# A change to a kernel

A Trainium2 kernel in raw Bass. Each change is traced through the code before it is run; then its result is given, and at the end why.

## The inputs

From the reference program:

~~~python
kernel_name = 'mk_gnn_ffn_d2_gnn_r8_9b8a14'
~~~

The reference program's inputs, by name, type and shape:

~~~text
x: float32 [1250, 512]
src: int32 [40000]
dst: int32 [40000]
L0_gnn_Ws_self: float32 [3, 512, 512]
L0_gnn_Ws_neigh: float32 [3, 512, 512]
L0_gnn_bs: float32 [3, 512]
L0_ffn_gate_w: float32 [16, 512]
L0_ffn_expert_bias: float32 [16]
L0_ffn_shared_gate_up: float32 [1024, 512]
L0_ffn_shared_down: float32 [512, 512]
L0_ffn_expert_gate_up: float32 [16, 1024, 512]
L0_ffn_expert_down: float32 [16, 512, 512]
L1_gnn_norm1_g: float32 [512]
L1_gnn_norm1_b: float32 [512]
L1_gnn_norm2_g: float32 [512]
L1_gnn_norm2_b: float32 [512]
L1_gnn_W_conv: float32 [512, 512]
L1_gnn_b_conv: float32 [512]
L1_gnn_Wq: float32 [512, 512]
L1_gnn_Wk: float32 [512, 512]
L1_gnn_Wv: float32 [512, 512]
L1_gnn_Wo: float32 [512, 512]
L1_gnn_proj: float32 [256, 64]
L1_ffn_input_patterns: float32 [256, 512]
L1_ffn_process_input_weights: float32 [1024, 256]
L1_ffn_process_values: float32 [1024, 256]
L1_ffn_output_input_weights: float32 [256, 256]
L1_ffn_output_patterns: float32 [256, 512]
~~~

## The kernel

This version passes the check below. Parts that the changes do not touch are left out, as marked.

~~~python
from contextlib import ExitStack
import concourse.bass as bass
import concourse.mybir as mybir
F32 = mybir.dt.float32
F32R = mybir.dt.float32r
BF16 = mybir.dt.bfloat16
FP16 = mybir.dt.float16
I32 = mybir.dt.int32
U32 = mybir.dt.uint32
ALU = mybir.AluOpType
ACT = mybir.ActivationFunctionType
AX = mybir.AxisListType
N_TOK, D = 1250, 512
TP = 125
NT = N_TOK // TP
KD = D // 128
TOK_CHUNKS = [(0, 418), (418, 416), (834, 416)]
N_EDGES = 40000
ECH = N_EDGES // TP
RUN = 4
RUNS = ECH // RUN
WIN = 40
KEYS = NT * WIN
PASSES = -(-N_TOK // WIN)
FAR = 4096.0
EXACT = 256.0
TILE_MUL, TILE_SHIFT = 8389, 20
STATIC_RUNS = RUNS - 1
STEPS = 104
N_GNN = 3
NORM_EPS = 1e-5
N_EXP, TOP_K, D_FF = 16, 3, 512
HF = D_FF // 2
SLOTS = 128
UNIT = 32
PER_BLOCK = SLOTS // UNIT
MAX_UNITS = (N_TOK * TOP_K + N_EXP * (UNIT - 1)) // UNIT
DUMMY = MAX_UNITS
UNITS = MAX_UNITS + 2 * PER_BLOCK
N_SLOTS = UNITS * UNIT
FILL_FROM = N_SLOTS - 6 * SLOTS
N_TURNS = N_EXP + 2
W_UP = KD * 2 * D_FF
HEADS, DH, M_FEAT, N_DENSE = 8, 64, 256, 256
DENSE_TILES = -(-N_DENSE // TP)
K_EPS = 1e-6
N_PROC, D_PV, K_PROC = 1024, 256, 128
REPLACED = -3.0e38
GUESS = 1.17 / (N_PROC * 0.39894)
AIM = K_PROC - 8
SLOPE = 1.17 * N_PROC * 0.2059
class Count:
    def __init__(self):
        self.n = 0
    def up(self):
        self.n += 1
        return 1
def build(nc, a):
    with ExitStack() as ctx:
        def sb(name, shape, dt=F32):
            return ctx.enter_context(nc.sbuf_tensor("sb_" + name, shape, dt))[:]
        def sem(name):
            return ctx.enter_context(nc.semaphore(name))
        def sb_twice(name, shape):
            with nc.sbuf_tensor("sb_" + name, shape, F32) as plain:
                first = plain[:]
            return first, sb(name + "_r", shape, F32R)
        x_res = sb("x_res", [TP, NT, D])
        A_ROW = 1260
        a_reg = sb("a_reg", [128, NT * A_ROW])
        adj = a_reg[0:TP].rearrange("p (s n) -> p s n", s=NT)
        adj_hi = a_reg[0:TP].bitcast(BF16).rearrange("p (s n h) -> p s n h", s=NT, h=2)[:, :, :, 1]
        htok, htok_r = sb_twice("htok", [TP, NT, D])
        htok_flat = htok.rearrange("p t n -> p (t n)")
        hT_conv, hT_conv_r = sb_twice("hT_conv", [128, KD * N_TOK + KD * D])
        hT = hT_conv[:, 0:KD * N_TOK].rearrange("p (k n) -> p k n", k=KD)
        w_conv = hT_conv[:, KD * N_TOK:].rearrange("p (k n) -> p k n", k=KD)
        z_reg, z_reg_r = sb_twice("z_reg", [128, NT * D])
        w_reg, w_reg_r = sb_twice("w_reg", [128, 2, 6 * 1024])
        w_conv_flat = w_conv.rearrange("p k n -> p (k n)")
        blk = sb("blk", [128, 3584])
        ident = sb("ident", [128, 128])
        inv_deg = sb("inv_deg", [TP, NT])
        stats = sb("stats", [TP, NT, 6])
        mv = sb("mv", [TP, NT, 2])
        rstd = sb("rstd", [TP, NT])
        eps = sb("eps", [128, 1])
        zeros = sb("zeros", [1, 2], BF16)
        minus_exact = sb("minus_exact", [128, 1])
        z_last = sb("z_last", [TP, D], F32R)
        lo_sum = sb("lo_sum", [TP, NT + 1])
        lo_flag = sb("lo_flag", [1, 1], I32)
        ones_tp = sb("ones_tp", [TP, 1])
        ones_tp_b = sb("ones_tp_b", [TP, 1], BF16)
        reach = sb("reach", [RUNS, 2])
        widest = sb("widest", [TP, 2])
        more_i = sb("more_i", [TP, 1], I32)
        base_i = sb("base_i", [1, RUNS + 1], I32)
        turn_i = sb("turn_i", [1, PASSES], I32)
        win_at = sb("win_at", [TP, 3])
        win_key = sb("win_key", [TP, 3, RUN])
        gate_w = sb("gate_w", [128, KD, N_EXP])
        bias16 = sb("bias16", [TP, N_EXP])
        gating = sb("gating", [TP, NT, TOP_K])
        slot_i = sb("slot_i", [TP, TOP_K, NT], I32)
        list_i = sb("list_i", [TP, NT, TOP_K], I32)
        tok_id = sb("tok_id", [TP, NT], I32)
        picked = sb("picked", [TP, NT, N_EXP], BF16)
        before = sb("before", [TP, TP], BF16)
        ones_b = sb("ones_b", [TP, 128], BF16)
        n_unit_i = sb("n_unit_i", [128, N_EXP], I32)
        n_unit_f = sb("n_unit_f", [128, N_EXP])
        base_f = sb("base_f", [128, N_EXP])
        one16 = sb("one16", [128, N_EXP])
        sil, sil_r = sb_twice("sil", [128, 2, 418])
        n1 = sb("n1", [128, 2, KD])
        psum = ctx.enter_context(nc.psum_tensor("psum", [128, 8, 512], F32))
        rows_dram = nc.dram_tensor("rows", [N_TOK, D], F32).ap()
        list_dram = nc.dram_tensor("slot_tokens", [N_SLOTS, 1], I32).ap()
        outs_dram = nc.dram_tensor("slot_outs", [N_SLOTS, D], F32).ap()
        x_dram = a["x"].rearrange("(t p) d -> p t d", p=TP)
        o_dram = a["out"].rearrange("(t p) d -> t p d", p=TP)
        src_i = z_reg[0:TP, 0:ECH].bitcast(I32)
        dst_i = z_reg[0:TP, ECH:2 * ECH].bitcast(I32)
        tile_i = z_reg[0:TP, 2 * ECH:3 * ECH].bitcast(I32)
        def by_run(v):
            return v.rearrange("p (r j) -> p r j", j=RUN)
        dst_f, neg_lo, key0, key, gap = (blk[0:TP, 1536 + n * ECH:1536 + (n + 1) * ECH] for n in range(5))
        sq_lo = [blk[0:TP, 3136 + n * 188:3136 + (n + 1) * 188].bitcast(BF16)[:, 0:3 * TP].rearrange(
            "p (j n) -> p j n", j=3) for n in range(2)]
        sil_flat = sil.rearrange("p h n -> p (h n)")
# ... lines 132 to 137 left out
        first_dst, base = (w_conv_flat[0:TP, 1600 + n * RUNS:1600 + (n + 1) * RUNS] for n in range(2))
# ... lines 139 to 143 left out
        TAIL = D - KD * TP
        self_tail = w_conv_flat[0:TP, 1928:1928 + NT * TAIL].rearrange("p (t n) -> p t n", t=NT)
        deg_row = blk[0:1, 1536:1536 + N_TOK]
        above = [v[0:TP].bitcast(BF16)[:, 0:N_TOK] for v in (w_conv_flat[:, 0:625], blk[:, 2800:3425])]
        w_flat = w_reg.rearrange("p s n -> p (s n)")
        w_gnn = w_flat.rearrange("p (m k n) -> p m k n", m=6, k=KD)
# ... lines 150 to 153 left out
        HALF_T = NT // 2
        z_hi_rows = [z_reg_r[0:TP, i * D:(i + 1) * D] for i in range(NT)]
        z_lo_rows = [htok_r[:, i, :] for i in range(NT)]
        count_ring = [hT_conv_r[0:TP, KD * N_TOK + n * HALF_T * TP:KD * N_TOK + (n + 1) * HALF_T * TP] for n in range(3)]
        rt = blk[0:TP, 16:16 + 2400]
        zero_list = blk[:, 2600:2600 + N_SLOTS // 128].bitcast(I32)
        zero_rows = blk[:, 2660:3172]
        def small(n, w=N_EXP * NT):
            return rt[:, n * w:(n + 1) * w]
        def by_tile(v):
            return v.rearrange("p (t n) -> p t n", t=NT)
        aff, score, hot, prod = (by_tile(small(n)) for n in (0, 1, 2, 3))
        ones_hot = [by_tile(small(4 + k)) for k in range(TOP_K)]
        exp_iota, rank = by_tile(small(7)), by_tile(small(8))
        top8 = small(9)[:, 0:8 * NT].rearrange("p (t n) -> p t n", t=NT)
        top8_i = small(10)[:, 0:8 * NT].bitcast(U32).rearrange("p (t n) -> p t n", t=NT)
        top8_f = small(11)[:, 0:8 * NT].rearrange("p (t n) -> p t n", t=NT)
        sel_aff = small(12)[:, 0:TOP_K * NT].rearrange("p (t n) -> p t n", t=NT)
        denom = small(12)[:, 40:40 + NT]
        slot_f = small(13)[:, 0:TOP_K * NT].rearrange("p (t n) -> p t n", t=NT)
        unit_i = small(14)[:, 0:TOP_K * NT].bitcast(I32).rearrange("p (t n) -> p t n", t=NT)
        unit_f = small(14)[:, 40:40 + TOP_K * NT].rearrange("p (t n) -> p t n", t=NT)
        logits_t = htok_flat[0:N_EXP, 0:N_TOK]
        hid_s = z_reg[:, 0:KD * N_TOK].rearrange("p (k n) -> p k n", k=KD)
        work = htok_flat[0:1, 1536:]
        vals = work[:, 0:4 * N_EXP].rearrange("p (v n) -> p v n", v=4)
        NUMBER, WHOLE, REST, FIRST = range(4)
        kinds = work[:, 64:96].rearrange("p (a n) -> p a n", a=2)
        kind_scan = work[:, 96:128].rearrange("p (a n) -> p a n", a=2)
        places = work[:, 128:160].rearrange("p (a n) -> p a n", a=2)
        at_turn = work[:, 160:160 + 2 * N_TURNS * N_EXP].rearrange("p (t n) -> p t n", n=N_EXP)
        turn_vals = work[:, 736:736 + 8 * N_TURNS * N_EXP].rearrange("p (t v n) -> p t v n", v=4, n=N_EXP)
        turn_iota = work[:, 3040:3040 + N_TURNS]
        whole_i = work[:, 3060:3076].bitcast(I32)
        pairs_i = work[:, 3076:3077].bitcast(I32)
        in_pairs, blocks_in, blocks_to, to_need = (work[:, 3080 + n * N_TURNS:3080 + (n + 1) * N_TURNS] for n in range(4))
        T_A, T_B = 0, N_TURNS
        T_VALUE, T_BLOCK, T_NEED, T_PAIRS, T_TURNS, T_END = (
            2 * N_TURNS, 8 * N_TURNS, 9 * N_TURNS, 10 * N_TURNS, 10 * N_TURNS + 1, 10 * N_TURNS + 2)
        TAB = T_END + 1
        tab_f = work[:, 3200:3200 + TAB]
        turns_f = tab_f[:, 0:8 * N_TURNS].rearrange("p (v t) -> p v t", v=4)
        tab_i = blk[0:1, 3230:3230 + TAB].bitcast(I32)
        shared_steps = [(o, w, f) for o, w in TOK_CHUNKS for f in range(KD)]
        xg = blk[:, 0:512]
        xgT = blk[:, 512:1024].rearrange("p (k n) -> p k n", k=KD)
        hid = blk[:, 1024:1536]
        hidT = blk[:, 1536:2048].rearrange("p (k n) -> p k n", k=KD)
        silg = blk[:, 2048:2560].rearrange("p (h n) -> p h n", h=2)
        y_blk = blk[:, 2560:3072]
        idx_all = blk[:, 3072:3072 + UNITS - PER_BLOCK + 1].bitcast(I32)
        idx = blk[:, 3220:3221].bitcast(I32)
        LAST_SLOT = 2
        a_slots = (1, 0)
        def expert_slot(slot):
            return w_reg[:, slot, :] if slot < LAST_SLOT else hT_conv[:, 0:6 * 1024]
        def expert_views(slot):
            w = expert_slot(slot)
            return (w[:, 0:W_UP].rearrange("p (k n) -> p k n", k=KD),
                    w[:, W_UP:].rearrange("p (k n) -> p k n", k=KD))
        ring = z_reg[0:TP, :].rearrange("p (r n) -> p r n", n=D)
        w_q, w_k, w_v = (w_reg[:, 1, n * 2048:(n + 1) * 2048].rearrange("p (k n) -> p k n", k=KD) for n in range(3))
        w_o = w_reg[:, 0, 0:2048].rearrange("p (k n) -> p k n", k=KD)
        rows3 = blk[0:TP, 0:1536].rearrange("p (m d) -> p m d", d=D)
        attn = blk[:, 1536:2560].rearrange("p (t d) -> p t d", d=D)
        projT = blk[:, 2560:2816]
        kv = blk[:, 2816:3076].rearrange("p (r m d) -> p r m d", r=2, m=2)
        mean_w = blk[0:TP, 3076:3201]
        half = blk[:, 3202:3204]
        s3 = blk[:, 3204:3584]
# ... lines 224 to 254 left out
        w_op = w_reg[:, 0, 5120:6144].rearrange("p (k n) -> p k n", k=2)
        actsT = z_reg[:, 0:2 * N_TOK].rearrange("p (k n) -> p k n", k=2)
        acts = a_reg[0:TP, 0:NT * N_PROC].rearrange("p (t n) -> p t n", n=N_PROC)
        wexp = [a_reg[0:TP, 10240:11264], a_reg[0:TP, 11264:12288], htok_flat[:, 4096:5120]]
# ... lines 259 to 285 left out
        v_own, g_own = (sem(n) for n in ("vector_own", "pool_own"))
        edge_pool, edge_vec, dst_turned, runs_spread = (
            sem(n) for n in ("edge_pool", "edge_vec", "dst_turned", "runs_spread"))
        IDENT, IOTAS, WIN_IOTA, TURNS, A_ZERO = 2, 4, 5, 7, 8
# ... lines 290 to 303 left out
        TOK_IOTAS, TURN_IOTA, BEFORE = 2, 3, 5
        LOGITS_TURNED, RANKS = 4, 5
        AFF = 4
        FILLS, ONES, PICKED, RANK_READ, SLOT, LIST, TABLE = 2, 4, 5, 6, 9, 10, 11
# ... lines 308 to 318 left out
        XN_COEF = KD + 1
        DIAG_MM, KM_MM, KMAX_TURNED, K_BIAS_MM = 1, 9, 10, 11
        MEAN_W, HALF, V_ONES, DIAG, KM_READ, K_MAX8, K_DIAG, K_BIAS = 1, 4, 5, 6, 14, 15, 17, 19
        head_pe, head_vec, head_act = (sem("head_" + n) for n in ("pe", "vec", "act"))
        K_MM, Q_MM, KV_MM, QF_TURNED, ATT_MM, PER_HEAD_PE = 1, 2, 3, 4, 5, 5
        KF, Q_BIAS, QF, KV_IN, ATT, PER_HEAD_VEC = 1, 2, 3, 4, 6, 6
        KF_EXP, QF_EXP, QFT_IN, PER_HEAD_ACT = 2, 4, 5, 5
# ... lines 326 to 340 left out
        def group(e, out, pairs):
            for n, (l, r) in enumerate(pairs):
                ins = e.matmul(out, l, r, start=(n == 0), stop=(n == len(pairs) - 1))
            return ins
        def tile(i):
            return slice(i * TP, (i + 1) * TP)
        def vec_moments(e, n, i):
            e.bn_stats(stats[:, i, :], x_res[:, i, :]).then_inc(v_own, v.up())
            e.wait_ge(v_own, v.n)
            e.bn_aggr(mv[:, i, :], stats[:, i, :]).then_inc(ln_moments, 1)
        def act_std(e, n, i):
            e.wait_ge(ln_moments, n * NT + i + 1)
            e.activation(rstd[:, i:i + 1], mv[:, i, 1:2], ACT.Sqrt, bias=eps[0:TP, :]).then_inc(ln_std, 1)
        def vec_rstd(e, n, i):
            e.wait_ge(ln_std, n * NT + i + 1)
            e.reciprocal(rstd[:, i:i + 1], rstd[:, i:i + 1]).then_inc(v_own, v.up())
            rstd_step[i] = v.n
        def vec_normed(e, n, i, out):
            e.wait_ge(v_own, rstd_step[i])
            e.tensor_scalar(out, x_res[:, i, :], mv[:, i, 0:1], rstd[:, i:i + 1],
                            ALU.subtract, ALU.mult).then_inc(ln_out, 1)
        def pe_turn(e, src, b):
            for k in range(KD):
                ins = e.transpose(psum[:, b, k * TP:(k + 1) * TP], src[:, k * 128:(k + 1) * 128], ident[0:TP, 0:TP])
            ins.then_inc(turned, 1)
        def act_turned(e, i, b, func=None):
            view = psum[:, b, 0:KD * TP].rearrange("p (k n) -> p k n", k=KD)
            if func is None:
                e.copy(hT[:, :, tile(i)], view).then_inc(hT_in, 1)
            else:
                e.activation(hT[:, :, tile(i)], view, func).then_inc(hT_in, 1)
        def every(t, first, gap):
            i, rest = divmod(t - first, gap)
            return [i] if rest == 0 and 0 <= i < NT else []
        def z_bank(l, i):
            return 3 + i % 2 if l == 0 else (l * NT + i) % 3
        def self_view(i):
            return hT[0:TP, :, tile(i)]
        def counts_at(l, n):
            at = (count_ring if l < N_GNN else conv_ring)
            return at[n % len(at)].rearrange("p (s n) -> p s n", s=HALF_T)
        FIRST_LN, FIRST_Z = 4, 10
        def of_tiles(t, s, first=0, last=NT):
            return [first + t - s] if 0 <= t - s < last - first else []
        v, g_ = Count(), Count()
        rstd_step = {}
        Z_BEFORE, SUMS_IN_TURNS = 4, 6
        conv_work = [[("z", Z_BEFORE + 2 * t), ("z", Z_BEFORE + 2 * t + 1)] for t in range(3)]
        conv_work += [[("sum", t)] for t in range(SUMS_IN_TURNS)]
        STAT_TILES = [(0, 4), (4, 7), (7, 10)]
        def turn_of(e, turn):
            return e.bass.s_assert_within(
                turn, 0, PASSES - 1,
                skip_runtime_bounds_check_because="there are PASSES turns at most")
        def run_of(e, run):
            return e.bass.s_assert_within(
                run, 0, RUNS - 1,
                skip_runtime_bounds_check_because="the loop ends before RUNS")
        def unit_of(e, u):
            return e.bass.s_assert_within(
                u, 0, DUMMY + PER_BLOCK,
                skip_runtime_bounds_check_because="the experts' units are MAX_UNITS at most, and a dummy's behind them")
        def from_table(e, column, turn, low, high):
            return e.value_load(tab_i[0:1, bass.ds(turn + column, 1)], min_val=low, max_val=high)
        def number_of(e, kind, turn):
            return from_table(e, T_VALUE * NUMBER + kind, turn, 0, N_EXP - 1)
        def whole_of(e, turn):
            return from_table(e, T_VALUE * WHOLE + T_A, turn, 1, N_TOK // SLOTS)
        def rest_of(e, kind, turn):
            return from_table(e, T_VALUE * REST + kind, turn, 1, PER_BLOCK)
        def first_of(e, kind, turn):
            return from_table(e, T_VALUE * FIRST + kind, turn, 0, DUMMY)
        def block_at(e, turn):
            return from_table(e, T_BLOCK, turn, 0, N_SLOTS // UNIT + 2 * N_TURNS)
        def pairs_of(e):
            return e.value_load(tab_i[0:1, T_PAIRS:T_PAIRS + 1], min_val=1, max_val=N_EXP // 2)
        def turns_of(e):
            return (e.value_load(tab_i[0:1, T_TURNS:T_TURNS + 1], min_val=2, max_val=N_EXP),
                    e.value_load(tab_i[0:1, T_END:T_END + 1], min_val=3, max_val=N_TURNS - 1))
        def sync_weights(e, x, slot):
            w = expert_slot(slot)
            one = a["w_expert"][bass.ds(x, 1)].rearrange("o c p n -> p (o c) n")
            chunks = w.rearrange("p (c n) -> p c n", n=512)
            e.dma_start(chunks[:, 0:W_UP // 512], one[:, 0:W_UP // 512]).then_inc(ld_up[slot], 16)
            e.dma_start(chunks[:, W_UP // 512:], one[:, W_UP // 512:]).then_inc(ld_down[slot], 16)
        def sync(e):
# ... lines 427 to 452 left out
            with e.Fori(0, pairs) as pair:
                for j in range(2):
                    for kind, slot in ((T_A, a_slots[j]), (T_B, LAST_SLOT)):
                        x = number_of(e, kind, pair * 2 + j)
                        free = 2 * j + (2 if kind == T_B else 1)
# ... lines 458 to 471 left out
            e.dma_start(n1[:, 1, :], a["L1_gnn_norm1_b"]).then_inc(ld_proj, 16)
            e.wait_ge(take_added, TOP_K * NT)
            e.dma_start(w_conv_flat, a["L1_gnn_W_conv"]).then_inc(ld_wconv, 16)
            e.dma_start(w_reg[:, 0, 0:KD * D], a["w_last"][:, 0:KD * D]).then_inc(ld_wo, 16)
# ... lines 476 to 487 left out
        def pool_take(e, i):
            for k in range(TOP_K):
                n = i * TOP_K + k
                r = n % NT
                if n >= NT:
                    e.wait_ge(take_added, n - NT + 1)
                e.indirect_dma_start(
                    ring[:, r, :], None, outs_dram,
                    bass.IndirectOffsetOnAxis(ap=slot_i[:, k, i:i + 1], axis=0)).then_inc(ld_take[r], 16)
        def pool_gather(e, g, unit, rows):
            e.tensor_copy(idx, idx_all[:, bass.ds(unit_of(e, unit), 1)]).then_inc(s_col, 1)
            e.wait_ge(s_col, g + 1)
            e.sem_inc(s_pass, 1)
            e.indirect_dma_start(xg[0:rows], None, rows_dram,
                                 bass.IndirectOffsetOnAxis(ap=idx[0:rows], axis=0)).then_inc(s_row, 16)
        def pool_rest(e, rest, g, unit):
            with e.Fori(0, rest) as i:
                e.wait_ge(s_xt, g + i + 1)
                pool_gather(e, g + i, unit + i, UNIT)
        def gpsimd(e):
# ... lines 508 to 534 left out
            for i in range(NT):
                for k in range(TOP_K):
                    e.indirect_dma_start(
                        list_dram, bass.IndirectOffsetOnAxis(ap=list_i[:, i, k:k + 1], axis=0),
                        tok_id[:, i:i + 1], None).then_inc(list_scattered, 16)
            e.wait_ge(list_scattered, 16 * NT * TOP_K)
            for n in range(4):
                e.wait_ge(rows_stored[n], 16 * len(range(n, NT, 4)))
            e.wait_ge(outs_filled, 16)
            e.wait_ge(route_vec, TABLE)
            for j in range(PER_BLOCK):
                e.dma_start(idx_all[j * UNIT:(j + 1) * UNIT, :],
                            list_dram.rearrange("(p c) o -> p (c o)", p=UNIT)[:, j:j + UNITS - PER_BLOCK + 1]).then_inc(s_idx, 16)
            e.memset(xg, 0.0).then_inc(g_own, g_.up())
            turns, end = turns_of(e)
            e.wait_ge(g_own, g_.n)
            e.wait_ge(s_idx, 16 * PER_BLOCK)
            with e.Fori(0, turns) as turn:
                g, rest_b = block_at(e, turn), rest_of(e, T_B, turn)
# ... lines 554 to 581 left out
        def act_z_hi(e, l, i, b):
            e.wait_ge(z_mm, l * NT + i + 1)
            e.copy(z_hi_rows[i], psum[0:TP, b, :]).then_inc(z_hi, 1)
        def act_counts(e, l, i):
            for h in range(2):
                n = 2 * i + h
                before_it = n - (3 if l < N_GNN else 4)
                if before_it >= 0:
                    e.wait_ge(neigh_mm if before_it % 2 else half_mm, l * NT + before_it // 2 + 1)
                elif n == 0 and l > 0:
                    e.wait_ge(neigh_mm, l * NT)
                e.copy(counts_at(l, n), adj[:, h * HALF_T:(h + 1) * HALF_T, tile(i)]).then_inc(counts_in, 1)
        def act_self(e, i):
            e.wait_ge(self_mm, i + 1)
            e.copy(self_view(i), psum[0:TP, 5, 0:KD * TP].rearrange("p (k n) -> p k n", k=KD)).then_inc(self_in, 1)
            e.copy(self_tail[:, i, :], psum[0:TP, 5, KD * TP:D]).then_inc(self_in, 1)
        def act_silu(e, n):
            o, w, f = shared_steps[n]
            e.wait_ge(gate_mm, n + 1)
            if n >= 2:
                e.wait_ge(hid_s_ready, n - 1)
            e.activation(sil[:, n % 2, 0:w], psum[:, 2 + 2 * (n % 3), 0:w], ACT.Silu).then_inc(sil_ready, 1)
        def act_copy_rows(e, g):
            e.wait_ge(s_xt, g + 2)
            e.copy(xgT.rearrange("p k n -> p (k n)"), psum[:, 0, :]).then_inc(s_xe, 1)
        def act_block(e, g, unit):
            for h in range(2):
                e.wait_ge(s_gu, g * 2 + h + 1)
                e.activation(silg[:, h, :], psum[:, 1 + h, 0:HF], ACT.Silu).then_inc(s_sil, 1)
            act_copy_rows(e, g + 1)
            e.wait_ge(s_dn, g + 1)
            e.wait_ge(s_out, g * 16 + 16)
            e.copy(y_blk, psum[:, 5, :]).then_inc(s_y, 1)
            e.wait_ge(s_y, g + 2)
            e.dma_start(outs_dram[bass.ds(unit_of(e, unit) * UNIT, SLOTS), :], y_blk).then_inc(s_out, 16)
        def act_unit(e, g, unit):
            e.wait_ge(s_gu, g * 2 + 2)
            e.activation(silg[:, 0, 0:128], psum[:, 1, 0:128], ACT.Silu).then_inc(s_sil, 2)
            act_copy_rows(e, g + 1)
            e.wait_ge(s_dn, g + 1)
            e.wait_ge(s_out, g * 16 + 16)
            e.copy(y_blk[:, 0:128], psum[:, 5, 0:128]).then_inc(s_y, 1)
            e.wait_ge(s_y, g + 2)
            e.dma_start(outs_dram[bass.ds(unit_of(e, unit) * UNIT, UNIT), :].rearrange("t (c n) -> c t n", c=KD),
                        y_blk[:, 0:128]).then_inc(s_out, 16)
        def act_rest(e, rest, g, unit):
            with e.Fori(0, rest) as i:
                act_unit(e, g + i, unit + i)
        def act_projected(e, n):
            if n < 4:
                e.wait_ge(qkv_mm, n + 1)
                e.mul(qk[n // 2][:, 2 * (n % 2):2 * (n % 2) + 2, :].rearrange("p f n -> p (f n)"),
                      psum[:, n, :], scale).then_inc(qk_in, 1)
            else:
                e.wait_ge(qkv_mm, 6)
                e.copy(v_ext[:, n - 4, :, 0:DH],
                       psum[:, n, :].rearrange("p (h d) -> p h d", h=HEADS)).then_inc(v_in, 1)
# ... lines 639 to 653 left out
        def act_head_products(e, h):
            e.wait_ge(head_pe, PER_HEAD_PE * h + QF_TURNED)
            if h >= 1:
                e.wait_ge(head_pe, PER_HEAD_PE * (h - 1) + ATT_MM)
            e.copy(qfT.rearrange("p m n -> p (m n)"), psum[:, 5, :]).then_inc(head_act, 1)
        def scalar(e):
# ... lines 660 to 718 left out
            e.dma_start(outs_dram[FILL_FROM:, :].rearrange("(b p) d -> p b d", p=SLOTS),
                        zero_rows.unsqueeze(1).to_broadcast([128, (N_SLOTS - FILL_FROM) // SLOTS, D])).then_inc(outs_filled, 16)
            e.wait_ge(x_gnn, NT)
            for c, (o, w) in enumerate(TOK_CHUNKS):
# ... lines 723 to 766 left out
            e.wait_ge(prep_pe, DIAG_MM)
            e.wait_ge(take_added, TOP_K * NT)
            for i in range(Z_BEFORE):
                act_z_hi(e, 3, i, 6 + i % 2)
# ... lines 771 to 855 left out
        def vec_z(e, l, i, b, lo_rows):
            e.wait_ge(z_hi, l * NT + i + 1)
            e.tensor_tensor(lo_rows[i], psum[0:TP, b, :], z_hi_rows[i].bitcast(F32), ALU.subtract).then_inc(z_lo, 1)
        def vec_first_node_sum(e, i):
            row, cols = node_row[:, i % 2, :], KD * TP
            e.wait_ge(self_in, 2 * i + 2)
            e.wait_ge(neigh_mm, i + 1)
            e.wait_ge(turned, NT + i - 1 if i >= 2 else NT)
            e.scalar_tensor_tensor(row[:, 0:cols].rearrange("p (k n) -> p k n", k=KD),
                                   psum[0:TP, 5 + i % 2, 0:cols].rearrange("p (k n) -> p k n", k=KD),
                                   inv_deg[:, i:i + 1], self_view(i), ALU.mult, ALU.add).then_inc(bias_added, 1)
            e.scalar_tensor_tensor(row[:, cols:], psum[0:TP, 5 + i % 2, cols:], inv_deg[:, i:i + 1],
                                   self_tail[:, i, :], ALU.mult, ALU.add).then_inc(bias_added, 1)
            e.wait_ge(bias_added, 2 * i + 2)
            e.tensor_tensor(row, row, bias_rows[:, 0, :], ALU.add).then_inc(node_sum, 1)
# ... lines 871 to 883 left out
        def vec_hidden(e, n):
            o, w, f = shared_steps[n]
            e.wait_ge(sil_ready, n + 1)
            e.wait_ge(up_mm, n + 1)
            e.tensor_tensor(hid_s[:, f, o:o + w], sil[:, n % 2, 0:w], psum[:, 3 + 2 * (n % 3), 0:w],
                            ALU.mult).then_inc(hid_s_ready, 1)
        def vec_turn_values(e):
            e.tensor_scalar(kinds[:, 0, :], vals[:, WHOLE, :], 1.0, None, ALU.is_ge).then_inc(v_own, v.up())
            e.scalar_tensor_tensor(vals[:, REST, :], vals[:, WHOLE, :], -float(PER_BLOCK), n_unit_f[0:1], ALU.mult,
                                   ALU.add).then_inc(v_own, v.up())
            e.tensor_copy(vals[:, NUMBER, :], exp_iota[0:1, 0, :]).then_inc(v_own, v.up())
            e.wait_ge(v_own, v.n)
            e.scalar_tensor_tensor(kinds[:, 1, :], n_unit_f[0:1], 1.0, kinds[:, 0, :], ALU.is_ge,
# ... lines 897 to 915 left out
        def vec_table(e):
# ... lines 917 to 920 left out
            e.tensor_scalar(turns_f[:, WHOLE:REST + 1, :], turns_f[:, WHOLE:REST + 1, :], 1.0, None,
                            ALU.max).then_inc(v_own, v.up())
            e.tensor_scalar(turns_f[:, FIRST, :], turns_f[:, FIRST, :], float(DUMMY), None, ALU.add).then_inc(v_own, v.up())
            e.tensor_single_scalar(pairs_i, pairs_i, 1, ALU.arith_shift_right).then_inc(v_own, v.up())
            e.wait_ge(v_own, v.n)
# ... lines 926 to 932 left out
            e.scalar_tensor_tensor(tab_f[:, T_END:T_END + 1], two, 1.0, kind_scan[:, 1, N_EXP - 1:], ALU.add,
                                   ALU.max).then_inc(v_own, v.up())
            e.tensor_scalar(in_pairs, turn_iota, two, None, ALU.is_le).then_inc(v_own, v.up())
            e.tensor_scalar(to_need, turn_iota, two, 2.0, ALU.add, ALU.add).then_inc(v_own, v.up())
            e.wait_ge(v_own, v.n)
            e.tensor_tensor(blocks_in, blocks_in, in_pairs, ALU.mult).then_inc(v_own, v.up())
            e.scalar_tensor_tensor(tab_f[:, T_NEED:T_NEED + N_TURNS], turn_iota, 2.0, to_need, ALU.mult,
                                   ALU.min).then_inc(v_own, v.up())
            e.wait_ge(v_own, v.n)
            e.tensor_tensor(blocks_in, blocks_in, turns_f[:, REST, T_B:T_B + N_TURNS], ALU.add).then_inc(v_own, v.up())
# ... lines 943 to 949 left out
        def vec_block(e, g):
            for h in range(2):
                e.wait_ge(s_sil, g * 2 + h + 1)
                e.tensor_tensor(hid[:, h * HF:(h + 1) * HF], silg[:, h, :], psum[:, 1 + h, HF:2 * HF],
                                ALU.mult).then_inc(s_hid, 1)
                e.wait_ge(s_ht, g * 2 + h + 1)
                e.tensor_copy(hidT[:, 2 * h:2 * h + 2, :].rearrange("p k n -> p (k n)"),
                              psum[:, 3 + h, 0:256]).then_inc(s_he, 1)
        def vec_unit(e, g):
            e.wait_ge(s_sil, g * 2 + 2)
            e.tensor_tensor(hid[:, 0:128], silg[:, 0, 0:128], psum[:, 1, 128:256], ALU.mult).then_inc(s_hid, 2)
            e.wait_ge(s_ht, g * 2 + 2)
            e.tensor_copy(hidT[:, 0, :], psum[:, 3, 0:128]).then_inc(s_he, 2)
        def vec_rest(e, rest, g):
            with e.Fori(0, rest) as i:
                vec_unit(e, g + i)
        def vec_taken(e, i):
            for k in range(TOP_K):
                if k == 1 and i >= 1:
                    vec_rstd(e, 2, i - 1)
                    vec_normed(e, 2, i - 1, htok[:, i - 1, :])
                n = i * TOP_K + k
                r = n % NT
                e.wait_ge(ld_take[r], 16 * (n // NT + 1))
                e.wait_ge(take_added, n)
                e.scalar_tensor_tensor(x_res[:, i, :], ring[:, r, :], gating[:, i, k:k + 1], x_res[:, i, :],
                                       ALU.mult, ALU.add).then_inc(take_added, 1)
        def vec_token_stats(e, c):
            first, last = STAT_TILES[c]
            e.wait_ge(hT_in, 4 * NT + last)
            for k in range(KD):
                e.bn_stats(bst[:, k, c, :], hT[:, k, first * TP:last * TP]).then_inc(v_own, v.up())
        def vec_head_features(e, h):
            r, bq = h % 2, 2 * (h % 2) + 1
            e.wait_ge(head_act, PER_HEAD_ACT * h + KF_EXP)
            e.tensor_scalar(kf[:, r], kf[:, r], inv_root_m, K_EPS, ALU.mult, ALU.add).then_inc(head_vec, 1)
            e.wait_ge(head_pe, PER_HEAD_PE * h + Q_MM)
            e.tensor_reduce(q_max[:, :, h], psum[:, bq, :].rearrange("p (t m) -> p t m", t=2), AX.X,
                            ALU.max).then_inc(v_own, v.up())
            e.wait_ge(v_own, v.n)
            e.scalar_tensor_tensor(q_bias[:, :, h], diag[:, 0, :, h], -1.0, q_max[:, :, h], ALU.mult,
                                   ALU.subtract).then_inc(head_vec, 1)
            e.wait_ge(head_act, PER_HEAD_ACT * h + QF_EXP)
            e.tensor_scalar(qf[:, r], qf[:, r], inv_root_m, K_EPS, ALU.mult, ALU.add).then_inc(head_vec, 1)
# ... lines 994 to 1008 left out
        def vec_convolved(e, i):
            e.wait_ge(neigh_mm, 3 * NT + i + 1)
            total = psum[0:TP, 6 + i % 2, :]
            e.scalar_tensor_tensor(total, total, inv_deg[:, i:i + 1], rows3[:, 0, :], ALU.mult,
                                   ALU.add).then_inc(v_own, v.up())
            e.wait_ge(v_own, v.n)
            e.scalar_tensor_tensor(htok[:, i, :], total, 0.0, htok[:, i, :], ALU.max, ALU.add).then_inc(conv_added, 1)
        def vec_guess(e, i):
            c = slice(i, i + 1)
            e.wait_ge(acts_in, 2 * i + 2)
            e.tensor_scalar(thr[:, c], act_sum[:, i, 0:1], act_sum[:, i, 1:2], GUESS, ALU.add,
                            ALU.mult).then_inc(thr_guess, 1)
            e.wait_ge(thr_guess, i + 1)
            e.tensor_scalar(step[:, c], thr[:, c], 0.8 / SLOPE, None, ALU.mult).then_inc(v_own, v.up())
            e.tensor_reduce(x_max[:, c], acts[:, i, :], AX.X, ALU.max).then_inc(v_own, v.up())
            e.wait_ge(v_own, v.n)
            e.tensor_scalar(neg_max[:, c], x_max[:, c], -1.0, None, ALU.mult).then_inc(neg_ready, 1)
        def vec_refine(e, i, done):
            c = slice(i, i + 1)
            e.tensor_scalar(left[:, c], cnt[:, c], -0.5, N_PROC / 2.0 - AIM, ALU.mult, ALU.add).then_inc(v_own, v.up())
            e.wait_ge(v_own, v.n)
            e.scalar_tensor_tensor(thr[:, c], left[:, c], step[:, c], thr[:, c], ALU.mult, ALU.add).then_inc(done, 1)
        def vec_choose(e, i):
            c, r = slice(i, i + 1), rest[:, i % 2, :]
            e.wait_ge(counted_c, i + 1)
            e.tensor_copy(cand[:, i, 0:1], thr[:, c]).then_inc(v_own, v.up())
            e.tensor_scalar(left[:, c], cnt[:, c], -1.0, float(K_PROC), ALU.mult, ALU.add).then_inc(v_own, v.up())
            e.scalar_tensor_tensor(r, acts[:, i, :], thr[:, c], acts[:, i, :], ALU.is_lt,
                                   ALU.mult).then_inc(v_own, v.up())
            e.wait_ge(v_own, v.n)
            e.max(cand[:, i, 1:9], r).then_inc(v_own, v.up())
            e.wait_ge(v_own, v.n)
            e.match_replace(r, cand[:, i, 1:9], r, REPLACED).then_inc(v_own, v.up())
            e.wait_ge(v_own, v.n)
            e.max(cand[:, i, 9:17], r).then_inc(v_own, v.up())
            e.wait_ge(v_own, v.n)
            e.wait_ge(iota_ready, 1)
# ... lines 1046 to 1075 left out
        def vec_keys(e):
            e.tensor_scalar(base, first_dst, float(N_TOK - WIN), None, ALU.min).then_inc(v_own, v.up())
            e.tensor_tensor(by_run(gap), by_run(dst_f), first_dst.unsqueeze(2).to_broadcast([TP, RUNS, RUN]),
                            ALU.subtract).then_inc(v_own, v.up())
            e.wait_ge(v_own, v.n)
            e.tensor_tensor(by_run(key), by_run(key0), base.unsqueeze(2).to_broadcast([TP, RUNS, RUN]),
                            ALU.subtract).then_inc(v_own, v.up())
            e.tensor_scalar(gap, gap, float(WIN), FAR, ALU.is_ge, ALU.mult).then_inc(v_own, v.up())
            e.wait_ge(v_own, v.n)
            e.tensor_tensor(key, key, gap, ALU.add).then_inc(edge_vec, 1)
        def vector(e):
# ... lines 1087 to 1098 left out
            e.wait_ge(v_own, v.n)
            e.scalar_tensor_tensor(neg_lo, tile_i, float(TP), src_i, ALU.mult, ALU.subtract).then_inc(edge_vec, 1)
            e.wait_ge(edge_vec, NEG_LO)
            e.scalar_tensor_tensor(key0, tile_i, float(WIN), dst_f, ALU.mult, ALU.add).then_inc(edge_vec, 1)
            e.wait_ge(dst_turned, 1)
            e.tensor_reduce(reach[:, 0:1], psum[0:RUNS, 0, 0:RUN * TP], AX.X, ALU.min).then_inc(v_own, v.up())
            e.tensor_reduce(reach[:, 1:2], psum[0:RUNS, 0, 0:RUN * TP], AX.X, ALU.max).then_inc(v_own, v.up())
            e.wait_ge(v_own, v.n)
            e.wait_ge(edge_pool, IDENT)
# ... lines 1108 to 1114 left out
            e.wait_ge(v_own, v.n)
            e.tensor_reduce(widest[:, 0:1], run_span, AX.X, ALU.max).then_inc(v_own, v.up())
            vec_keys(e)
            e.tensor_copy(base_i[:, 0:RUNS], base[0:1, :]).then_inc(edge_vec, 1)
# ... lines 1119 to 1204 left out
            e.wait_ge(flag_mm, 1)
            e.tensor_scalar(lo_flag, psum[0:1, 6, 0:1], 1.0, None, ALU.min).then_inc(flag_ready, 1)
            e.wait_ge(deg_turned, 1)
            e.tensor_scalar(inv_deg, psum[0:TP, 7, 0:NT], 1.0, None, ALU.max).then_inc(v_own, v.up())
            e.wait_ge(v_own, v.n)
            e.reciprocal(inv_deg, inv_deg).then_inc(v_own, v.up())
# ... lines 1211 to 1245 left out
            for i in range(NT):
                e.max(top8[:, i, :], score[:, i, :]).then_inc(v_own, v.up())
            e.wait_ge(v_own, v.n)
            for i in range(NT):
# ... lines 1250 to 1253 left out
            e.wait_ge(route_pool, TOK_IOTAS)
            for k in range(TOP_K):
                e.tensor_tensor(ones_hot[k], exp_iota, top8_f[:, :, k:k + 1].to_broadcast([TP, NT, N_EXP]),
                                ALU.is_equal).then_inc(v_own, v.up())
                e.wait_ge(v_own, v.n)
                e.tensor_tensor(prod, ones_hot[k], aff, ALU.mult).then_inc(v_own, v.up())
                e.wait_ge(v_own, v.n)
                e.tensor_reduce(sel_aff[:, :, k], prod, AX.X, ALU.add).then_inc(v_own, v.up())
                e.wait_ge(v_own, v.n)
            e.tensor_reduce(denom, sel_aff, AX.X, ALU.add).then_inc(v_own, v.up())
            e.wait_ge(v_own, v.n)
            e.tensor_scalar(denom, denom, 1e-9, None, ALU.add).then_inc(v_own, v.up())
            e.wait_ge(v_own, v.n)
            e.reciprocal(denom, denom).then_inc(v_own, v.up())
            e.wait_ge(v_own, v.n)
            e.tensor_tensor(gating, sel_aff, denom.unsqueeze(2).to_broadcast([TP, NT, TOP_K]),
                            ALU.mult).then_inc(v_own, v.up())
            e.tensor_tensor(hot, ones_hot[0], ones_hot[1], ALU.add).then_inc(v_own, v.up())
            e.wait_ge(v_own, v.n)
            e.tensor_tensor(picked, hot, ones_hot[2], ALU.add).then_inc(route_vec, 1)
            for n in range(3):
                vec_hidden(e, n)
            e.wait_ge(route_pe, RANKS)
            e.tensor_scalar(n_unit_i, psum[:, 0, 256:256 + N_EXP], float(UNIT - 1), None, ALU.add).then_inc(v_own, v.up())
            e.tensor_scalar(whole_i, psum[0:1, 0, 256:256 + N_EXP], -1.0, 0.0, ALU.add, ALU.max).then_inc(v_own, v.up())
            e.wait_ge(v_own, v.n)
            e.tensor_single_scalar(n_unit_i, n_unit_i, UNIT.bit_length() - 1,
                                   ALU.arith_shift_right).then_inc(v_own, v.up())
            e.tensor_single_scalar(whole_i, whole_i, SLOTS.bit_length() - 1,
                                   ALU.arith_shift_right).then_inc(v_own, v.up())
            e.wait_ge(v_own, v.n)
            e.tensor_copy(n_unit_f, n_unit_i).then_inc(v_own, v.up())
            e.tensor_copy(vals[:, WHOLE, :], whole_i).then_inc(v_own, v.up())
            e.wait_ge(v_own, v.n)
            e.tensor_tensor_scan(base_f, one16, n_unit_f, 0.0, ALU.mult, ALU.add).then_inc(v_own, v.up())
            e.wait_ge(v_own, v.n)
            e.tensor_tensor(base_f, base_f, n_unit_f, ALU.subtract).then_inc(v_own, v.up())
            e.wait_ge(v_own, v.n)
            e.tensor_scalar(vals[:, FIRST, :], base_f[0:1], -float(DUMMY), None, ALU.add).then_inc(v_own, v.up())
            e.wait_ge(v_own, v.n)
            e.tensor_scalar(base_f, base_f, float(UNIT), None, ALU.mult).then_inc(v_own, v.up())
            e.wait_ge(v_own, v.n)
            e.tensor_tensor(rank, psum[0:TP, 0, 0:NT * N_EXP].rearrange("p (t n) -> p t n", t=NT),
                            base_f[0:TP].unsqueeze(1).to_broadcast([TP, NT, N_EXP]), ALU.add).then_inc(route_vec, 1)
            e.wait_ge(route_vec, RANK_READ)
            for k in range(TOP_K):
                e.tensor_tensor(prod, ones_hot[k], rank, ALU.mult).then_inc(v_own, v.up())
                e.wait_ge(v_own, v.n)
                e.tensor_reduce(slot_f[:, :, k], prod, AX.X, ALU.add).then_inc(v_own, v.up())
                e.wait_ge(v_own, v.n)
                e.tensor_copy(slot_i[:, k, :], slot_f[:, :, k]).then_inc(route_vec, 1)
            e.wait_ge(route_vec, SLOT)
            e.tensor_single_scalar(unit_i, slot_i.rearrange("p k t -> p t k"), UNIT.bit_length() - 1,
                                   ALU.arith_shift_right).then_inc(v_own, v.up())
            e.wait_ge(v_own, v.n)
            e.tensor_scalar(unit_f, unit_i, -float(N_SLOTS - 1), None, ALU.mult).then_inc(v_own, v.up())
            e.wait_ge(v_own, v.n)
            e.scalar_tensor_tensor(list_i, slot_f, float(UNITS), unit_f, ALU.mult, ALU.add).then_inc(route_vec, 1)
            vec_hidden(e, 3)
            vec_turn_values(e)
# ... lines 1314 to 1322 left out
            with e.Fori(0, turns) as turn:
                g, rest_b = block_at(e, turn), rest_of(e, T_B, turn)
                vec_rest(e, rest_b, g)
                g = g + rest_b
                whole, rest_a = whole_of(e, turn), rest_of(e, T_A, turn)
                with e.Fori(0, whole) as i:
                    vec_block(e, g + i)
# ... lines 1330 to 1333 left out
            for i in range(NT):
                vec_taken(e, i)
                e.wait_ge(take_added, TOP_K * (i + 1))
                vec_moments(e, 2, i)
                if i == DENSE_TILES:
                    e.wait_ge(stored, 1)
                    e.wait_ge(experts_over, 1)
                    e.memset(mean_w, 1.0 / N_TOK).then_inc(prep_vec, 1)
                    e.memset(half, 0.0).then_inc(prep_vec, 1)
                    e.wait_ge(prep_vec, MEAN_W + 1)
# ... lines 1344 to 1406 left out
            for i in range(NT):
                if i > SUMS_IN_TURNS:
                    vec_convolved(e, i)
                e.wait_ge(conv_added, i + 1)
                e.wait_ge(ha_in, min(i, 3) + 1)
                e.tensor_tensor(htok[:, i, :], htok[:, i, :], h_attn[:, min(i, DENSE_TILES), :],
                                ALU.add).then_inc(y_ready, 1)
# ... lines 1414 to 1459 left out
        def pe_z(e, l, i, w, b):
            group(e, psum[0:TP, b, :], [(hT[:, k, tile(i)], w[:, k, :]) for k in range(KD)]).then_inc(z_mm, 1)
# ... lines 1462 to 1497 left out
        def pe_shared_up(e, n):
            o, w, f = shared_steps[n]
            bg = 2 + 2 * (n % 3)
            w_gu, _ = expert_views(0)
            if n >= 3:
                e.wait_ge(sil_ready, n - 2)
            group(e, psum[:, bg, 0:w], [(w_gu[:, k, f * 128:(f + 1) * 128], hT[:, k, o:o + w])
                                        for k in range(KD)]).then_inc(gate_mm, 1)
            if n >= 3:
                e.wait_ge(hid_s_ready, n - 2)
            group(e, psum[:, bg + 1, 0:w], [(w_gu[:, k, D_FF + f * 128:D_FF + (f + 1) * 128], hT[:, k, o:o + w])
                                            for k in range(KD)]).then_inc(up_mm, 1)
        def pe_turn_rows(e, g):
            e.wait_ge(s_row, g * 16 + 16)
            for k in range(KD):
                ins = e.transpose(psum[:, 0, k * 128:(k + 1) * 128], xg[:, k * 128:(k + 1) * 128], ident)
            ins.then_inc(s_xt, 1)
        def pe_turn_hidden(e, g, h):
            e.wait_ge(s_hid, g * 2 + h + 3)
            if h == 0:
                e.wait_ge(s_he, g * 2 + 2)
            for k in range(2):
                ins = e.transpose(psum[:, 3 + h, k * 128:(k + 1) * 128],
                                  hid[:, h * HF + k * 128:h * HF + (k + 1) * 128], ident)
            ins.then_inc(s_ht, 1)
# ... lines 1523 to 1569 left out
        def pe_rest(e, rest, slot, landing, g):
            with e.Fori(0, rest) as i:
                pe_unit(e, slot, landing, g + i)
        def pe_slot_free(e):
            e.matmul(psum[0:1, 6, 0:2], ident[:, 0:1], ident[:, 0:2], start=True, stop=True).then_inc(slot_free, 1)
        def pe_turn_normed(e, i):
            e.wait_ge(ln_out, 2 * NT + i + 1)
            if i >= 2:
                e.wait_ge(hT_in, 4 * NT + i - 1)
            pe_turn(e, htok[:, i, :], 6 + i % 2)
        def pe_conv_z(e, i):
            e.wait_ge(xn_ready, KD)
            if i >= 2:
                e.wait_ge(z_lo, 3 * NT + i - 1)
            pe_z(e, 3, i, w_conv, 6 + i % 2)
        def pe_conv_sum(e, flag, i):
            e.wait_ge(z_lo, 4 * NT)
            if i >= 2:
                e.wait_ge(conv_added, i - 1)
            pe_neighbours(e, flag, 3, i, 6 + i % 2, conv_lo_rows)
        def pe_features(e, n, h, b):
            rows = slice(64 * (h % 2), 64 * (h % 2) + 64)
            for s in range(2):
                ins = e.matmul(psum[:, b, s * 256:(s + 1) * 256], qk[n][rows, h // 2, s * 128:(s + 1) * 128],
                               projT[rows, :], start=True, stop=True)
            return ins
        def pe_head_features(e, h):
            if h >= 2:
                e.wait_ge(head_act, PER_HEAD_ACT * (h - 2) + QF_EXP)
            pe_features(e, 1, h, 2 * (h % 2)).then_inc(head_pe, 1)
            pe_features(e, 0, h, 2 * (h % 2) + 1).then_inc(head_pe, 1)
# ... lines 1601 to 1913 left out
def by_blocks(w):
    import numpy as np
    k = w.shape[0] // 128
    return np.ascontiguousarray(w.reshape(k, 128, -1).transpose(1, 0, 2)).reshape(128, -1)
# ... lines 1918 to 1944 left out
def kernel(**inputs):
    import numpy as np
    import concourse.bacc as bacc
    from concourse.bass_utils import run_bass_kernel_spmd
    nc = bacc.Bacc("TRN2", target_bir_lowering=False, num_devices=1)
    arrays = host_arrays(inputs)
    aps = {n: nc.dram_tensor(n, list(v.shape), mybir.dt.from_np(v.dtype), kind="ExternalInput").ap()
           for n, v in arrays.items()}
    aps["out"] = nc.dram_tensor("out", [N_TOK, D], F32, kind="ExternalOutput").ap()
    build(nc, aps)
    r = run_bass_kernel_spmd(nc, [arrays], core_ids=[0])
    return np.asarray(r.results[0]["out"])
~~~

## The check

Each version is built for the chip and then run in the instruction-level simulator with its race detector on. The run must end, and the outputs must be finite and agree with the reference within bounds. A version can fail by a data race, a semaphore race, a deadlock, NaN or inf, wrong values, a read of memory that it has not written, or a refusal by the build. The simulator fills memory that was never written with NaN and refuses most reads of bytes that still belong to an earlier tile.

## Change 1, to the kernel above

~~~diff
--- before.py
+++ after.py
@@ -34,11 +34,11 @@
 SLOTS = 128
 UNIT = 32
 PER_BLOCK = SLOTS // UNIT
-MAX_UNITS = (N_TOK * TOP_K + N_EXP * (UNIT - 1)) // UNIT
+MAX_UNITS = (N_TOK * TOP_K + N_EXP * (2 * UNIT - 1)) // UNIT
 DUMMY = MAX_UNITS
 UNITS = MAX_UNITS + 2 * PER_BLOCK
 N_SLOTS = UNITS * UNIT
-FILL_FROM = N_SLOTS - 6 * SLOTS
+FILL_FROM = N_TOK * TOP_K // SLOTS * SLOTS
 N_TURNS = N_EXP + 2
 W_UP = KD * 2 * D_FF
 HEADS, DH, M_FEAT, N_DENSE = 8, 64, 256, 256
@@ -110,6 +110,8 @@
         ones_b = sb("ones_b", [TP, 128], BF16)
         n_unit_i = sb("n_unit_i", [128, N_EXP], I32)
         n_unit_f = sb("n_unit_f", [128, N_EXP])
+        whole_i = sb("whole_i", [128, N_EXP], I32)
+        whole_f = sb("whole_f", [128, N_EXP])
         base_f = sb("base_f", [128, N_EXP])
         one16 = sb("one16", [128, N_EXP])
         sil, sil_r = sb_twice("sil", [128, 2, 418])
@@ -184,7 +186,6 @@
         at_turn = work[:, 160:160 + 2 * N_TURNS * N_EXP].rearrange("p (t n) -> p t n", n=N_EXP)
         turn_vals = work[:, 736:736 + 8 * N_TURNS * N_EXP].rearrange("p (t v n) -> p t v n", v=4, n=N_EXP)
         turn_iota = work[:, 3040:3040 + N_TURNS]
-        whole_i = work[:, 3060:3076].bitcast(I32)
         pairs_i = work[:, 3076:3077].bitcast(I32)
         in_pairs, blocks_in, blocks_to, to_need = (work[:, 3080 + n * N_TURNS:3080 + (n + 1) * N_TURNS] for n in range(4))
         T_A, T_B = 0, N_TURNS
@@ -202,7 +203,7 @@
         silg = blk[:, 2048:2560].rearrange("p (h n) -> p h n", h=2)
         y_blk = blk[:, 2560:3072]
         idx_all = blk[:, 3072:3072 + UNITS - PER_BLOCK + 1].bitcast(I32)
-        idx = blk[:, 3220:3221].bitcast(I32)
+        idx = blk[:, 3228:3229].bitcast(I32)
         LAST_SLOT = 2
         a_slots = (1, 0)
         def expert_slot(slot):
@@ -1275,7 +1276,7 @@
                 vec_hidden(e, n)
             e.wait_ge(route_pe, RANKS)
             e.tensor_scalar(n_unit_i, psum[:, 0, 256:256 + N_EXP], float(UNIT - 1), None, ALU.add).then_inc(v_own, v.up())
-            e.tensor_scalar(whole_i, psum[0:1, 0, 256:256 + N_EXP], -1.0, 0.0, ALU.add, ALU.max).then_inc(v_own, v.up())
+            e.tensor_scalar(whole_i, psum[:, 0, 256:256 + N_EXP], float(UNIT - 1), None, ALU.add).then_inc(v_own, v.up())
             e.wait_ge(v_own, v.n)
             e.tensor_single_scalar(n_unit_i, n_unit_i, UNIT.bit_length() - 1,
                                    ALU.arith_shift_right).then_inc(v_own, v.up())
@@ -1283,7 +1284,14 @@
                                    ALU.arith_shift_right).then_inc(v_own, v.up())
             e.wait_ge(v_own, v.n)
             e.tensor_copy(n_unit_f, n_unit_i).then_inc(v_own, v.up())
-            e.tensor_copy(vals[:, WHOLE, :], whole_i).then_inc(v_own, v.up())
+            e.tensor_copy(whole_f, whole_i).then_inc(v_own, v.up())
+            e.wait_ge(v_own, v.n)
+            e.tensor_copy(vals[:, WHOLE, :], whole_f[0:1]).then_inc(v_own, v.up())
+            e.tensor_scalar(base_f, whole_f, 1.0, None, ALU.min).then_inc(v_own, v.up())
+            e.wait_ge(v_own, v.n)
+            e.scalar_tensor_tensor(base_f, whole_f, float(PER_BLOCK), base_f, ALU.mult, ALU.add).then_inc(v_own, v.up())
+            e.wait_ge(v_own, v.n)
+            e.tensor_tensor(n_unit_f, n_unit_f, base_f, ALU.max).then_inc(v_own, v.up())
             e.wait_ge(v_own, v.n)
             e.tensor_tensor_scan(base_f, one16, n_unit_f, 0.0, ALU.mult, ALU.add).then_inc(v_own, v.up())
             e.wait_ge(v_own, v.n)
~~~

### Trace

1. The hunks in order.
- Constants: `MAX_UNITS` uses `2 * UNIT - 1`, and `FILL_FROM` becomes `N_TOK * TOP_K // SLOTS * SLOTS`. `DUMMY`, `UNITS`, `N_SLOTS`, `zero_list`, `idx_all`, `list_dram` and `outs_dram` follow.
- Two new SBUF tensors, `whole_i` (I32) and `whole_f`, each [128, 16].
- The old `whole_i` view in `work` goes.
- `idx` moves from `blk` column 3220 to 3228.
- The Vector sizing code: `whole_i` adds 31 instead of -1 with a max of 0, on all 128 partitions.
- Further Vector code: `whole_f`, a temporary use of `base_f`, and a max into `n_unit_f`, all on `v_own`.

2. The constants. Before: (3750 + 496) // 32 = 132, `UNITS` 140, `N_SLOTS` 4480, `FILL_FROM` 4480 - 768 = 3712. After: (3750 + 1008) // 32 = 148, `DUMMY` 148, `UNITS` 156, `N_SLOTS` 4992, `FILL_FROM` 29 * 128 = 3712. The fill reshape needs (4992 - 3712) to divide by 128: 1280 / 128 = 10. Rows below 3712 must be written by experts: the units are contiguous and hold at least 3750 rows, so at least 118 units, or 3776 rows. The fill starts at the same row as before and reaches the new end.

3. Do the `blk` views still fit? `zero_list` is 2600 : 2600 + 39 = 2639, below `zero_rows` at 2660, and 39 * 128 = 4992 exactly. `idx_all` is 3072 : 3072 + 153 = 3225. The old `idx` column 3220 would now lie inside it; the new one, 3228, lies past it and below `tab_i` at 3230. `tab_i` takes TAB = 183 words, to 3413. `y_blk` ends at 3072. The later users `half` (3202) and `s3` (3204) overlap `idx_all`, as they overlapped part of it before. The printed write of `half` stands behind `e.wait_ge(experts_over, 1)`. The left-out lines hold the uses of `zero_list`, which are not judged here.

4. The load of `idx_all`. `list_dram.rearrange("(p c) o -> p (c o)", p=UNIT)` has c = 4992 / 32 = 156. For j = 0 the slice is 0:153, for j = 3 it is 3:156. The last one ends exactly at 156, in bounds. Each destination is 32 partitions by 153 columns, so the shapes agree.

5. List placement: `list_i` = slot * `UNITS` - unit * (`N_SLOTS` - 1). For slot = 32u + r that is 156 * (32u + r) - 4991u = 156r + u, the row-major place of row r, column u. Largest product 4991 * 156 = 778,596, below 2^24, so the Vector engine's fp32 is exact.

6. Sizing by hand, with whole = (count + 31) >> 7 and n = (count + 31) >> 5, then n = max(n, 4 * whole + min(whole, 1)).
- count 0: whole 0, n 0.
- count 96: 127 >> 7 = 0, n = 3, rest 3.
- count 97: whole 1, n = 4 raised to 5, rest 1.
- count 128: whole 1, n = 4 raised to 5, rest 1.
- count 129: whole 1, n = 5, rest 1.
- count 224: 255 >> 7 = 1, n = 7, rest 3.
- count 225: whole 2, n = 8 raised to 9, rest 1.
So `REST` = n - 4 * whole, which `vals[:, REST, :]` computes from the raised `n_unit_f[0:1]`, is 1 to 3 wherever an expert has rows. That meets `rest_of`'s bounds of 1 to `PER_BLOCK`.

7. Is a whole block followed by an empty unit harmful? For count 128 the four units of the block cover all rows; the fifth unit holds no scattered slot. `slot_i` comes from `base_f + rank`, so `pool_take` never names it. The raised `n_unit_f` feeds `tensor_tensor_scan`, so the next expert starts after the empty unit and no slots overlap. The padding per expert is at most 31 + 32 = 63 rows, which is the new term in `MAX_UNITS`. Whether every list entry is pre-filled is in left-out lines; padding rows already existed in every partly filled unit.

8. Dummy entries. `FIRST` is stored as base - 148 and `vec_table` adds 148 back, so an unset entry gives 148. `WHOLE` and `REST` are raised to 1 there. A dummy block uses unit 148, and a rest after it 152, equal to `DUMMY + PER_BLOCK`, the bound of `unit_of` and the last of 153 columns. Row 152 * 32 + 32 = 4896, inside 4992. A block at 148 ends at row 4864.

9. `whole_of` is bounded by 1250 // 128 = 9. The new formula gives (1250 + 31) >> 7 = 10 for counts of 1249 or 1250. Can that arise? Only an expert chosen by practically every token reaches it, while the mean is 3750 / 16 = 234. `setup_inputs` is not printed, so this stays a small risk, not a finding.

10. Order on the Vector engine. The Trainium skill (VectorE: DVE Perf Modes) warns that the DRAIN after every DVE op does not make a same-engine read after write safe, so each step needs a wait or an explicit drain.
- `whole_i` and `n_unit_i` are written, then waited for before the shifts.
- The shifts are waited for before `n_unit_f` and `whole_f` are written.
- A wait precedes the copy to `vals` and the `min` into `base_f`.
- A wait precedes the `scalar_tensor_tensor`, which reads `whole_f` and `base_f` and writes `base_f` in place, element by element.
- A wait precedes the `max` into `n_unit_f`.
- The existing `e.wait_ge(v_own, v.n)` then precedes the scan, which overwrites `base_f` after the `max` has read it.
Every added instruction increments `v_own` through `v.up()`, so all later thresholds shift together. No link is left open.

11. Operands. `psum[:, 0, 256:272]` is already read on 128 partitions by the `n_unit_i` line after `RANKS`; the new `whole_i` read follows that same wait. One PSUM input, SBUF output, legal. The shift works I32 to I32. `whole_f[0:1]` to `vals[:, WHOLE, :]` is [1, 16] both sides. All two-input operations start at partition 0. `whole_f` and `whole_i` are written on all 128 partitions before any read.

12. Space per partition. Large tensors: 20480 + 50400 + 20480 + 28192 + 20480 + 49152 + 14336 = 203,520, counting each `sb_twice` pair once because the plain one is released first. Then `ident` 512, `z_last` 2048, `sil` 3344: 209,424. The other printed small tensors before the change come to 2832: 212,256. The usable size in the Trainium skill (SBUF — State Buffer) is about 208 KiB, 212,992. The new tensors add 128, making 212,384. If each tensor were rounded to 32 bytes, roughly 480 more would give 212,864, still 128 below. Tight, but it fits on the printed allocations; the exact rounding of the builder is not shown.

13. Loop coupling. Experts with 97 to 128 rows move from kind B to kind A. `kinds[:, 0, :]` takes `WHOLE >= 1`, and the pair and turn counts derive from the same `vals`. The engines that loop over the blocks read `whole_of`, `rest_of` and `block_at` from one table, so their trip counts remain equal. The internals of `vec_table`, `pe_unit` and `pe_block` are partly left out and not judged.

14. Weighing. No certain fault was found. The riskiest new access is the wider `idx_all` beside the moved `idx`; `blk[:, 3228:3229]` clears 3225 and stays under 3230. The reused `base_f` closes at the wait before the scan. What remains open is the narrow SBUF margin and the bound of 9 in `whole_of`. The forecast is a pass.

Verdict before the run: it passes the check (chance of passing: 84 in 100).

### Result

The version was refused by the build.

~~~text
AssertionError: ran out of SBUF while allocating tensor sb_n1 (dt.float32[128, 2, 4]); need 32B, have 16B (base=229328, top=229344)
  line 1962, in kernel: build(nc, aps)
  line 118, in build: n1 = sb("n1", [128, 2, KD])
  line 61, in sb: return ctx.enter_context(nc.sbuf_tensor("sb_" + name, shape, dt))[:]
~~~

## Trying a fix

The build ran out of SBUF at `sb_n1`: 2 * 4 fp32 values need 32B, but only 16B remain between base=229328 and top=229344. The change set this off with two new [128, 16] tensors, `whole_i` and `whole_f`, each 64 bytes per partition, allocated ahead of `n1`. Without those 128 bytes, 144 would remain, so `n1` would fit. Step 12 noted a tight margin but judged that it fitted. A repair must recover at least 16 bytes. Dropping one tensor would do for `n1`; reusing storage for both adds no allocation at all. `base_f` is free until the shifted `whole_i` has been converted. `n_unit_i` is free once `n_unit_f` holds its values, provided a wait separates that read from the write of `whole_f`.

~~~diff
--- before.py
+++ after.py
@@ -111,7 +111,7 @@
         n_unit_i = sb("n_unit_i", [128, N_EXP], I32)
         n_unit_f = sb("n_unit_f", [128, N_EXP])
-        whole_i = sb("whole_i", [128, N_EXP], I32)
-        whole_f = sb("whole_f", [128, N_EXP])
         base_f = sb("base_f", [128, N_EXP])
+        whole_i = base_f.bitcast(I32)
+        whole_f = n_unit_i.bitcast(F32)
         one16 = sb("one16", [128, N_EXP])
         sil, sil_r = sb_twice("sil", [128, 2, 418])
@@ -1285,4 +1285,5 @@
             e.wait_ge(v_own, v.n)
             e.tensor_copy(n_unit_f, n_unit_i).then_inc(v_own, v.up())
+            e.wait_ge(v_own, v.n)
             e.tensor_copy(whole_f, whole_i).then_inc(v_own, v.up())
             e.wait_ge(v_own, v.n)
~~~

Both additions become views, so the named allocations return to their earlier total and `n1` has its 32 bytes. The new wait closes the read of `n_unit_i` before `whole_f` overwrites it; the existing next wait closes the read of `whole_i` before `base_f` is rewritten. The new risk is lifetime, and no printed line needs the overwritten values later. The build stopped before any run, so a fault in the left-out table or expert code could still show. Chance of passing: 86 in 100.

The patched version passed the check.

The run confirms the cure: with `whole_i` and `whole_f` as views the build has room for `n1`, and the result passes the check in the simulator; it was not run on a chip. The change's sizing stays whole. Given up are the old values of `n_unit_i` and `whole_i` and the independence of two copies, now separated by a wait that the aliasing needs. Neither view was tested alone.

## Why change 1 failed

The rule comes from the message: at its turn in the allocation, each tensor must fit between `base` and `top`. `n1` itself is unchanged; what protected it in the passing kernel was the spare room there, and the old `whole_i` took none of it: that was a view in `work`, so removing it gave nothing back.

On a chip. The build refuses this version, so no program exists and nothing reaches a chip.

The trace in hindsight. Step 12 failed: "Tight, but it fits on the printed allocations". Its sums hold on recount: 212,256 B before, 212,384 B after, and 212,864 B with its allowance for rounding. The false part is the limit. It took "about 208 KiB" as exactly 212,992 B available to the kernel's own tensors. The 224 KiB of the SBUF page is 229,376 B, and the message puts the top 32 B lower. Adding the 16 KiB scratch to 212,864 gives 229,248, whereas `n1` would have ended at 229,360 or higher, so at least 112 B more lie below it than the sum holds; the message does not say what they are. With the 32 B at the top these are at least 144 B, which exceed the 128 B margin.

All `sb` calls up to `n1` are printed, so the thin margin was visible, and the step itself noted that the rounding was not shown, yet the forecast still gave 84.

Step 9 left the bound of 9 in `whole_of` open. The patched version keeps it and passes; that does not settle counts of 1249 or 1250.

To carry over. When a change adds an SBUF tensor to a nearly full kernel, whether it is new or replaces a view, count the added bytes against the remaining margin. A margin of about a hundred bytes against a limit known only as "about 208 KiB" does not support a confident pass.
